# A change to a kernel

A Trainium2 kernel in raw Bass. Each change is traced through the code before it is run; then its result is given, and at the end why.

## The inputs

From the reference program:

~~~python
kernel_name = 'mk_audio_tower_d1_tok_audfeat256_r4_673788'
~~~

The reference program's inputs, by name, type and shape:

~~~text
x: float32 [64, 256, 64]
L0_tok_W_qry: float32 [64, 64]
L0_tok_W_key: float32 [64, 64]
L0_tok_v: float32 [64]
L0_tok_b: float32 [64]
L0_attn_WQ: float32 [64, 512]
L0_attn_WK: float32 [64, 512]
L0_attn_WV: float32 [64, 512]
L0_attn_Wout: float32 [512, 64]
L0_attn_bout: float32 [64]
L0_ffn_Wg: float32 [8, 64]
L0_ffn_bg: float32 [8]
L0_ffn_W1: float32 [8, 256, 64]
L0_ffn_b1: float32 [8, 256]
L0_ffn_W2: float32 [8, 64, 256]
L0_ffn_b2: float32 [8, 64]
~~~

## The kernel

This version passes the check below. Parts that the changes do not touch are left out, as marked.

~~~python
import concourse.bass as bass
import concourse.mybir as mybir
import numpy as np
from contextlib import ExitStack
F32 = mybir.dt.float32
F32R = mybir.dt.float32r
BF16 = mybir.dt.bfloat16
I32 = mybir.dt.int32
ALU = mybir.AluOpType
ACT = mybir.ActivationFunctionType
AX = mybir.AxisListType
BATCH, LENGTH, C = 64, 256, 64
WIN = 9
TOKENS = LENGTH - WIN + 1
HALF = TOKENS // 2
PAIR = 2 * TOKENS
HEADS, HP = 8, 4
# ... lines 18 to 21 left out
PADDED = 4 * QUARTER
# ... lines 23 to 25 left out
GLANCE, WINDOW, GRAM, PEAK, ATTEND = "glance", "window", "gram", "peak", "attend"
SETTLE, MIX = "settle", "mix"
LAG = {GLANCE: 0, WINDOW: 1, GRAM: 1, PEAK: 2, ATTEND: 2, SETTLE: 3, MIX: 4}
TURNS = PAIRS + LAG[MIX]
STEADY = LAG[MIX]
# ... lines 31 to 39 stand in the diff
TOK_ORDER = [("sc", WINDOW), ("scn", WINDOW), ("mt", PEAK), ("et", WINDOW), ("rp", WINDOW), ("agg", WINDOW),
             ("hn", WINDOW), ("nst", WINDOW), ("xt", GLANCE), ("kq", GLANCE)]
MID_ORDER = [("op", SETTLE), ("h2n", SETTLE), ("n2st", SETTLE), ("gate", SETTLE), ("gaten", SETTLE)]
CONSTS = {}
# ... lines 44 to 51 left out
class Turn:
    def __init__(self, c, j=None):
        self.c, self.j = c, j
    def ago(self, n):
        return Turn(self.c - n, self.j)
    def value(self, per, plus):
        if self.j is None:
            return per * self.c + plus
        return self.j * (2 * per) + (per * self.c + plus)
    def pair(self, stage):
        return Turn(self.c - LAG[stage], self.j)
# ... lines 63 to 67 left out
    def rounds(self, per, plus):
        if self.j is None:
            return per * (self.c // 2) + plus
        return self.j * per + (per * (self.c // 2) + plus)
class Ring:
    def __init__(self, nc, ctx, name, order, slots, banks):
        self.order, self.slots, self.banks = order, slots, banks
        self.filled = [ctx.enter_context(nc.semaphore(f"{name}_filled{n}")) for n in range(slots)]
        self.drained = [ctx.enter_context(nc.semaphore(f"{name}_drained{n}")) for n in range(slots)]
    def use(self, step, turn):
        names = [s for s, _ in self.order]
        if turn.j is None:
            n = sum(Turn(c).active(stage) for c in range(turn.c) for _, stage in self.order)
            n += sum(turn.active(stage) for _, stage in self.order[:names.index(step)])
            return n % self.slots, n // self.slots
        start = sum(Turn(c).active(stage) for c in range(STEADY) for _, stage in self.order)
        n = start + len(names) * (turn.c - STEADY) + names.index(step)
        return n % self.slots, turn.j * (2 * len(names) // self.slots) + n // self.slots
def hold(eng, sem, value):
    if not isinstance(value, int) or value > 0:
        eng.wait_ge(sem, value)
def hi_half(ap):
    return ap.bitcast(BF16).rearrange("p (n two) -> p n two", two=2)[:, :, 1]
def audio_tower(nc, io):
    ctx = ExitStack()
    with ctx:
        def sb(name, shape, dt=F32):
            return ctx.enter_context(nc.sbuf_tensor(name, shape, dt))
        def sem(name):
            return ctx.enter_context(nc.semaphore(name))
        const = sb("const", [128, CONST_KEPT])
        key_w = sb("key_w", [128, 128])
        qry_w = sb("qry_w", [128, 128])
# ... lines 101 to 108 stand in the diff
        g_wlo = sb("g_wlo", [128, 128], F32R)
        g_b = sb("g_b", [128, 1])
        w1_hi = sb("w1_hi", [128, EXPERTS * HID], F32R)
# ... lines 112 to 125 left out
        wt = sb("wt", [128, PADDED])
        band = sb("band", [128, 2, 2, 128])
        ht = sb("ht", [128, 2, TOKENS])
        stat = sb("stat", [HALF, 2, 8, 4])
# ... lines 130 to 141 stand in the diff
        rden = sb("rden", [128, TOKENS])
        pick = sb("pick", [128, 8, 128], BF16)
        room = sb("room", [128, 4, 8, C])
        room_flat = room[:, :, :, :].rearrange("p q e c -> p (q e c)")
        utn = room_flat[:, 0:2 * HP * TOKENS].rearrange("p (b h s) -> p b h s", b=2, h=HP)
        yw = room[0:HALF]
        h2t = sb("h2t", [128, TOKENS])
# ... lines 149 to 163 left out
        psum = ctx.enter_context(nc.psum_tensor("psum", [128, 8, 512], F32))
        big = Ring(nc, ctx, "big", BIG_ORDER, 2, 2)
        sums = Ring(nc, ctx, "sums", SUM_ORDER, 2, 1)
        tok = Ring(nc, ctx, "tok", TOK_ORDER, 1, 1)
        mid = Ring(nc, ctx, "mid", MID_ORDER, 1, 1)
        def big_ps(slot):
            return psum[:, 2 * slot:2 * slot + 2, :]
        def sum_ps(slot):
            return psum[:, 4 + slot, :]
        tok_ps, mid_ps = psum[:, 6, :], psum[:, 7, :]
        def cst(name, rows=128):
            a, b = CONSTS[name]
            return const[0:rows, a:b]
        ident = cst("ident")
        wq_in = prob[0:64, 0, 0:512]
# ... lines 179 to 185 stand in the diff
        w1_in = hid[:, 0:3, :, :].rearrange("p a b n -> p (a b n)")[:, 0:EXPERTS * HID]
        zeroed = sem("zeroed")
        loaded = sem("loaded")
        w_mapped_pe = sem("w_mapped_pe")
        w_mapped = sem("w_mapped")
        x_loaded = [sem("x_loaded0"), sem("x_loaded1")]
        t_summed = sem("t_summed")
        tanh_done = sem("tanh_done")
        s_shifted = sem("s_shifted")
# ... lines 195 to 206 stand in the diff
        gate_shifted = sem("gate_shifted")
        gate_exped = sem("gate_exped")
        comb_ready = sem("comb_ready")
        y_summed = sem("y_summed")
        out_ready = sem("out_ready")
        out_stored = [sem("out_stored0"), sem("out_stored1")]
        dve_step = sem("dve_step")
# ... lines 214 to 229 left out
        def _(sp):
            sp.dma_start(const[:, :], io["const"][:, 0:CONST_KEPT]).then_inc(first_loaded, 16)
            sp.wait_ge(zeroed, 1)
            for w, name in ((key_w, "W_key"), (qry_w, "W_qry")):
                for b in range(2):
                    sp.dma_start(w[64 * b:64 * b + 64, 64 * b:64 * b + 64], io[name]).then_inc(first_loaded, 16)
            def set_up():
# ... lines 237 to 246 left out
                sp.wait_ge(zeroed, 2)
                for to, of in loads:
                    sp.dma_start(to, of).then_inc(loaded, 16)
# ... lines 250 to 254 left out
            def run(turn):
                if turn.active(GLANCE):
                    p = turn.pair(GLANCE)
                    if turn.j is not None or p.c >= 2:
                        sp.wait_ge(tok.filled[0], tok.use("agg", turn.ago(1))[1] + 1)
                    for b in range(2):
                        sp.dma_start(xin[:, p.buf, :, b, :],
                                     dram(x_v, p)[:, :, :, b, :].rearrange("a p l c -> p (a l) c")
                                     ).then_inc(x_loaded[p.buf], 16)
                if turn.active(PEAK):
# ... lines 265 to 272 stand in the diff
                    for par in range(2):
                        row = 64 * par + C - 1
                        sp.dma_start(den[8 * par:8 * par + 8, :],
                                     ut[row:row + 1, :, :, :].rearrange("o b h s -> o (b h) s")
                                     ).then_inc(den_loaded[p.buf], 16)
                if turn.active(MIX):
                    p = turn.pair(MIX)
                    sp.wait_ge(out_ready, p.value(1, 1))
# ... lines 281 to 285 left out
            for n in range(2):
                sp.wait_ge(out_stored[n], 32 * (PAIRS // 2))
        @block.gpsimd
        def _(pool):
            def expert_sum(turn):
                p = turn.pair(MIX)
                for half in range(2):
                    slot, n = big.use(f"yn{half}", turn)
                    pool.wait_ge(big.drained[slot], n + 1)
                    q = yw[:, 2 * half:2 * half + 2]
                    step = p.value(8, 4 * half)
                    for i, width in enumerate((4, 2, 1)):
                        nc.gpsimd.tensor_tensor(q[:, :, 0:width, :], q[:, :, 0:width, :],
                                                q[:, :, width:2 * width, :], ALU.add).then_inc(y_summed, 1)
# ... lines 300 to 302 left out
                    last = nc.gpsimd.tensor_tensor(res[:, p.buf, 2 * half:2 * half + 2, :], q[:, :, 0, :],
# ... lines 304 to 306 left out
                    else:
                        last.then_inc(out_ready, 1)
                        pool.wait_ge(out_ready, p.value(1, 1))
                        pool.sem_inc(y_summed, 1)
            def query_plus_key(turn):
                p = turn.pair(GLANCE)
                slot, n = tok.use("kq", turn)
                pool.wait_ge(tok.drained[slot], n + 1)
                if turn.active(WINDOW):
                    pool.wait_ge(tok.filled[0], tok.use("sc", turn)[1] + 1)
                rows = PADDED // WIN
                q = kq[:, 1, 0:PADDED].rearrange("p (a e) -> p a e", e=WIN)
                k = kq[:, 0, 0:PADDED + WIN].rearrange("p (a e) -> p a e", e=WIN)
                for r in range(WIN):
                    t = tanh[:, r, :].rearrange("p (a e) -> p a e", e=WIN)
                    last = nc.gpsimd.tensor_tensor(t[:, :, 0:r + 1], q[:, :, 0:r + 1],
# ... lines 323 to 336 left out
        def _(act):
            act.wait_ge(loaded, 16 * N_LOADS)
            def relu(turn, e):
# ... lines 340 to 351 left out
                last.then_inc(big.drained[slot], 1)
            def expert_out(turn, ep):
# ... lines 354 to 358 left out
                nc.scalar.activation(yt[:, ep, :], sum_ps(slot)[:, 0:PAIR], ACT.Identity,
                                     bias=b2[:, ep:ep + 1]).then_inc(sums.drained[slot], 1)
            def scores_exp(turn, i):
# ... lines 362 to 367 left out
                nc.scalar.activation(prob[0:HALF, i % 4, :].rearrange("p (k n) -> p k n", k=2),
                                     big_ps(slot)[0:HALF, :, 0:PAIR], ACT.Exp).then_inc(big.drained[slot], 1)
            def attn_sums(turn, i):
                slot, n = sums.use(f"av{i}", turn)
                if i % 2 == 0 and turn.active(SETTLE):
                    s, m = big.use(f"rb{i // 2}", turn)
                    act.wait_ge(big.drained[s], m + 1)
# ... lines 375 to 377 left out
                nc.scalar.activation(ut[:, i // 2, 2 * (i % 2):2 * (i % 2) + 2, :],
                                     sum_ps(slot)[:, 0:PAIR].rearrange("p (k n) -> p k n", k=2), ACT.Copy
                                     ).then_inc(sums.drained[slot], 1)
                if i == HP - 1:
                    s, m = sums.use("av2", turn)
                    act.wait_ge(sums.drained[s], m + 1)
                    act.wait_ge(sums.drained[slot], n + 1)
                    act.sem_inc(ut_done, 1)
            def window_exp(turn):
                act.wait_ge(s_shifted, turn.pair(WINDOW).value(1, 1))
                nc.scalar.activation(sexp[:, :, :], sexp[:, :, :], ACT.Exp).then_inc(s_exped, 1)
            def residual(turn):
# ... lines 390 to 393 left out
                nc.scalar.activation(h2[:, p.buf, :, :].rearrange("p q c -> p (q c)"),
                                     mid_ps[0:HALF, 0:4 * C], ACT.Copy).then_inc(mid.drained[slot], 1)
            def norm1_cols(turn):
# ... lines 397 to 402 left out
                nc.scalar.activation(nst[:, p.buf, :], tok_ps[:, 0:PAIR], ACT.Copy).then_inc(tok.drained[slot], 1)
            def norm2_cols(turn):
                p = turn.pair(SETTLE)
                slot, n = mid.use("n2st", turn)
                if turn.j is not None or p.c >= 2:
                    s, m = big.use("l1_7", turn.ago(1))
                    act.wait_ge(big.filled[s], m + 1)
                act.wait_ge(mid.filled[slot], n + 1)
                nc.scalar.activation(n2st[:, p.buf, :], mid_ps[:, 0:PAIR], ACT.Copy).then_inc(mid.drained[slot], 1)
            def gate_bias(turn):
                slot, n = mid.use("gate", turn)
                act.wait_ge(mid.filled[slot], n + 1)
                nc.scalar.activation(gt[:, :], mid_ps[:, 0:PAIR], ACT.Identity, bias=g_b[:, :]
                                     ).then_inc(mid.drained[slot], 1)
# ... lines 417 to 431 stand in the diff
                nc.scalar.activation(t, t, ACT.Tanh, bias=tok_b[:, :]).then_inc(tanh_done, 1)
            def maxima(turn):
# ... lines 434 to 440 stand in the diff
            def run(turn):
                win, glance, gram, peak = (turn.active(s) for s in (WINDOW, GLANCE, GRAM, PEAK))
                attend, settle, mix = turn.active(ATTEND), turn.active(SETTLE), turn.active(MIX)
# ... lines 444 to 459 left out
                attend and scores_exp(turn, 4)
                attend and scores_exp(turn, 5)
                attend and attn_sums(turn, 0)
# ... lines 463 to 478 stand in the diff
                attend and attn_sums(turn, 3)
            turns(act, run)
        @block.vector
        def _(dve):
            count = {"base": 0, "n": 0}
            def link(ins):
                count["n"] += 1
                ins.then_inc(dve_step, 1)
                dve.wait_ge(dve_step, count["base"] + count["n"])
            V = nc.vector
            V.memset(key_w[:, :], 0.0)
            V.memset(qry_w[:, :], 0.0).then_inc(zeroed, 1)
            for t in (wt[:, :], rden[:, :], xt[:, :], kq[:, :, :], sc[:, :], sn[:, :, :], g_w, g_b[:, :]):
                V.memset(t, 0.0)
            V.memset(nn[:, :, :, C - 1:C], 1.0).then_inc(zeroed, 1)
            dve.wait_ge(zeroed, 2)
            dve.wait_ge(first_loaded, 16 * FIRST_LOADS)
            def set_up():
                dve.wait_ge(loaded, 16 * N_LOADS)
                of = cst("pick").rearrange("p (k par o) -> p k par o", par=2, o=1)
                V.tensor_copy(pick[:, :, :].rearrange("p k (par c) -> p k par c", par=2),
                              of.broadcast_to([128, 8, 2, C]))
                V.tensor_scalar(vplace[:, :, :], vplace[:, :, :], tok_v[:, 0:1], None,
                                ALU.mult).then_inc(w_mapped, 1)
                for hi, lo, of in ((w1_hi, w1_lo, w1_in), (g_whi, g_wlo, g_w)):
                    link(V.tensor_copy(hi[:, :], of))
                    V.tensor_tensor(lo[:, :], of, hi[:, :], ALU.subtract).then_inc(w_mapped, 1)
                dve.wait_ge(w_mapped_pe, 1)
                V.tensor_copy(wq_map[:, :, :, :], psum[:, 0, 0:HP * C].rearrange("p (h o c) -> p h o c", h=HP, o=1)
                              .broadcast_to([128, HP, 2, C]))
                V.tensor_copy(wkv_map[:, :, :, :].rearrange("p k h c -> p (k h c)"), psum[:, 1, 0:2 * HP * C]
                              ).then_inc(w_mapped, 1)
# ... lines 511 to 528 stand in the diff
                link(V.tensor_scalar(s[:, 1, :], s[:, 0, :], -1.0 / C, None, ALU.mult))
                ins = V.tensor_tensor(c, src, s[:, 1, :].rearrange("p (q o) -> p q o", o=1)
                                      .broadcast_to([HALF, 4, C]), ALU.add)
                if freed is None:
                    link(ins)
                else:
                    ins.then_inc(freed[0], 1)
                    dve.wait_ge(freed[0], freed[1])
                link(V.tensor_tensor(q, c, c, ALU.mult))
                link(V.tensor_reduce(s[:, 2, :], q, AX.X, ALU.add))
                link(V.tensor_scalar(s[:, 2, :], s[:, 2, :], 1.0 / C, EPS, ALU.mult, ALU.add))
                v, y, t = s[:, 2, :], s[:, 3, :], s[:, 4, :]
                link(V.tensor_single_scalar(y.bitcast(I32), v.bitcast(I32), 1, ALU.logical_shift_right))
                link(V.tensor_scalar(y.bitcast(I32), y.bitcast(I32), -1.0, float(RSQRT_GUESS), ALU.mult, ALU.add))
                for _ in range(3):
# ... lines 544 to 551 stand in the diff
                    ins = V.tensor_tensor(t[32 * n + 32:32 * n + 32 + rows, :], whole, hi_half(whole), ALU.subtract)
                    if n == 0:
                        link(ins)
                return ins
            def invert(turn):
                p = turn.pair(SETTLE)
                dve.wait_ge(den_loaded[p.buf], p.rounds(32, 32))
                if turn.j is not None or p.c >= 1:
# ... lines 560 to 563 left out
            def normalise(turn, b):
                if b == 0:
                    hold(dve, out_ready, turn.pair(MIX).value(1, 0))
                    if turn.j is not None or turn.pair(SETTLE).c >= 1:
                        dve.wait_ge(mid.filled[0], mid.use("op", turn.ago(1))[1] + 1)
                slot, n = big.use(f"rb{b}", turn)
                dve.wait_ge(big.filled[slot], n + 1)
                V.tensor_tensor(utn[:, b, :, :].rearrange("p (k r) s -> p k (r s)", k=2), big_ps(slot)[:, :, 0:PAIR],
                                ut[:, b, :, :].rearrange("p (k r) s -> p k (r s)", k=2), ALU.mult
                                ).then_inc(big.drained[slot], 1)
            def weigh(turn, half):
# ... lines 575 to 580 left out
                dve.wait_ge(comb_ready, p.value(1, 1))
                dve.wait_ge(big.filled[slot], n + 1)
                V.tensor_tensor(yw[:, 2 * half:2 * half + 2].rearrange("p q e c -> p (q e) c"),
                                big_ps(slot)[0:HALF].rearrange("p k (e c) -> p (k e) c", c=C),
                                comb[:, p.buf, 2 * half:2 * half + 2, :].rearrange("p q (e o) -> p (q e) o", o=1)
                                .broadcast_to([HALF, 16, C]), ALU.mult).then_inc(big.drained[slot], 1)
            def row_max(turn, i):
                four, b, st = i // 4, i // 2 % 2, i % 2
                slot, n = big.use(f"mx{i}", turn)
# ... lines 590 to 597 stand in the diff
                dve.wait_ge(tok.filled[slot], n + 1)
                V.tensor_copy(to, of).then_inc(tok.drained[slot], 1)
            def softmax_shift(turn):
                slot, n = tok.use("scn", turn)
                dve.wait_ge(tok.filled[slot], n + 1)
                s = (tok_ps[0:QUARTER, 0:128].rearrange("p (j m) -> p j m", m=32)[:, :, 0:2 * WIN]
                     .rearrange("p j (b r) -> p j b r", b=2))
                link(V.tensor_reduce(smax[:, :].rearrange("p (j b) -> p j b", b=2), s, AX.X, ALU.max))
                V.tensor_tensor(sexp[:, :, :].rearrange("p (j b) r -> p j b r", b=2), s,
                                smax[:, :].rearrange("p (j b o) -> p j b o", b=2, o=1)
                                .broadcast_to([QUARTER, 4, 2, WIN]), ALU.subtract).then_inc(tok.drained[slot], 1)
                dve.wait_ge(tok.drained[slot], n + 1)
                dve.sem_inc(s_shifted, 1)
            def softmax_norm(turn):
                dve.wait_ge(s_exped, turn.pair(WINDOW).value(1, 1))
                link(V.tensor_reduce(ssum[:, :], sexp[:, :, :], AX.X, ALU.add))
                link(V.reciprocal(srec[:, :], ssum[:, :]))
                V.tensor_tensor(sn[0:QUARTER, :, 0:2 * WIN].rearrange("p j (b r) -> p j b r", b=2),
                                sexp[:, :, :].rearrange("p (j b) r -> p j b r", b=2),
                                srec[:, :].rearrange("p (j b o) -> p j b o", b=2, o=1)
                                .broadcast_to([QUARTER, 4, 2, WIN]), ALU.mult).then_inc(s_normed, 1)
            def window_pieces(turn):
                if turn.j is not None or turn.pair(WINDOW).c >= 1:
                    dve.wait_ge(tok.filled[0], tok.use("rp", turn.ago(1))[1] + 1)
                slot, n = tok.use("et", turn)
                dve.wait_ge(tok.filled[slot], n + 1)
                V.tensor_copy(wt[0:32, :], tok_ps[0:32, 0:PADDED]).then_inc(tok.drained[slot], 1)
                dve.wait_ge(tok.drained[slot], n + 1)
                pieces(wt, 32).then_inc(w_split, 1)
            def band_weights(turn):
                slot, n = tok.use("rp", turn)
                dve.wait_ge(tok.filled[slot], n + 1)
                V.tensor_tensor(band[:, :, :, :].rearrange("p b t w -> p b (t w)"),
                                tok_ps[:, 0:512].rearrange("p (b w) -> p b w", b=2),
                                cst("band").rearrange("p (o w) -> p o w", o=1).broadcast_to([128, 2, 256]),
                                ALU.mult).then_inc(tok.drained[slot], 1)
            def residual(turn):
                slot, n = mid.use("op", turn)
                dve.wait_ge(mid.filled[slot], n + 1)
                V.scalar_tensor_tensor(h2t[:, :], mid_ps[:, 0:TOKENS], o_bias[:, 0:1],
                                       ht[:, turn.pair(SETTLE).buf, :], ALU.add, ALU.add
                                       ).then_inc(mid.drained[slot], 1)
            def window_out(turn):
                if turn.active(SETTLE):
                    slot, n = mid.use("op", turn)
                    dve.wait_ge(mid.drained[slot], n + 1)
                tok_copy(turn, "agg", ht[:, turn.pair(WINDOW).buf, :], tok_ps[:, 0:TOKENS])
            def norm1(turn):
                p = turn.pair(WINDOW)
                slot, n = tok.use("hn", turn)
                dve.wait_ge(tok.filled[slot], n + 1)
                if turn.j is not None or p.c >= 2:
# ... lines 650 to 661 stand in the diff
                dve.wait_ge(mid.drained[slot], n + 1)
                layer_norm(1, h2[:, p.buf], n2, C)
                if turn.j is not None or p.c >= 1:
                    dve.wait_ge(mid.filled[0], mid.use("n2st", turn.ago(1))[1] + 1)
                link(V.tensor_copy(n2hl[:, :, 0:C], n2[:, :, :]))
                V.tensor_tensor(n2hl[:, :, C:2 * C], n2[:, :, :], n2hl[:, :, 0:C], ALU.subtract
                                ).then_inc(n2_split, 1)
            def gate_scores(turn):
                slot, n = mid.use("gaten", turn)
                dve.wait_ge(mid.filled[slot], n + 1)
                V.tensor_copy(lg[:, :, :], mid_ps[0:HALF, :].rearrange("p (q e) -> p q e", q=4)[:, :, 0:EXPERTS]
                              ).then_inc(mid.drained[slot], 1)
                dve.wait_ge(mid.drained[slot], n + 1)
                link(V.tensor_reduce(gmax[:, :], lg[:, :, :], AX.X, ALU.max))
                V.tensor_tensor(gexp[:, :, :], lg[:, :, :], gmax[:, :].rearrange("p (q o) -> p q o", o=1)
                                .broadcast_to([HALF, 4, EXPERTS]), ALU.subtract).then_inc(gate_shifted, 1)
            def gate_top2(turn):
# ... lines 679 to 688 left out
                link(V.tensor_tensor(beats[:, :, :, :], duel[:, :, :, :],
                                     duel[:, :, :, :].rearrange("p q e f -> p q f e"), ALU.subtract))
                link(V.tensor_reduce(rank[:, :, :], beats[:, :, :, :], AX.X, ALU.add))
                link(V.tensor_tensor(rank[:, :, :], rank[:, :, :],
                                     cst("rankmax", HALF).rearrange("p (o e) -> p o e", o=1)
                                     .broadcast_to([HALF, 4, EXPERTS]), ALU.is_lt))
                dve.wait_ge(gate_exped, p.value(1, 1))
                link(V.tensor_tensor(rank[:, :, :], rank[:, :, :], gexp[:, :, :], ALU.mult))
                link(V.tensor_reduce(gmax[:, :], rank[:, :, :], AX.X, ALU.add))
# ... lines 698 to 709 stand in the diff
            def run(turn):
                win, glance, gram = turn.active(WINDOW), turn.active(GLANCE), turn.active(GRAM)
                settle, mix = turn.active(SETTLE), turn.active(MIX)
                win and tok_copy(turn, "sc", sc[:, 0:QUARTER], tok_ps[:, 0:QUARTER])
# ... lines 714 to 719 left out
                win and band_weights(turn)
                settle and residual(turn)
                win and window_out(turn)
# ... lines 723 to 730 stand in the diff
                mix and weigh(turn, 0)
                mix and weigh(turn, 1)
# ... lines 733 to 740 stand in the diff
                gram and row_max(turn, 6)
                gram and row_max(turn, 7)
                settle and gate_top2(turn)
# ... lines 744 to 760 left out
        def _(pe):
            mm = nc.tensor.matmul
            pe.wait_ge(zeroed, 2)
            pe.wait_ge(first_loaded, 16 * FIRST_LOADS)
            def set_up():
                pe.wait_ge(loaded, 16 * N_LOADS)
                for k, w in enumerate((wq_in, wk_in, wv_in)):
                    for hp in range(HP):
                        at = hp * C if k == 0 else ((k - 1) * HP + hp) * C
# ... lines 770 to 772 left out
            def set_up_products():
                pe.wait_ge(w_mapped, 4)
                for par in range(2):
                    r = slice(64 * par, 64 * par + 64)
                    for hp in range(HP):
                        at = slice(hp * C, hp * C + C)
# ... lines 779 to 782 left out
            def flip(out, of, last=None):
                rows = of.shape[0]
                return nc.tensor.transpose(out, of, ident[0:rows, 0:rows])
            def free(ring, step, turn):
                slot, n = ring.use(step, turn)
                hold(pe, ring.drained[slot], n)
                return slot
            def ln_cols(q):
                at = (q % 2) * TOKENS + (q // 2) * HALF
                return slice(at, at + HALF)
            def inverses(turn, b):
                if b == 0:
                    pe.wait_ge(den_inverted, turn.pair(SETTLE).value(1, 1))
# ... lines 796 to 800 left out
            def layer1(turn, e):
                p = turn.pair(MIX)
                if e == 0:
                    pe.wait_ge(mid.drained[0], mid.use("n2st", turn.ago(1))[1] + 1)
                slot = free(big, f"l1_{e}", turn)
                for c in range(2):
                    at = slice((2 * e + c) * 128, (2 * e + c + 1) * 128)
# ... lines 808 to 811 left out
            def layer2(turn, ep):
                for e in (2 * ep, 2 * ep + 1):
                    s, m = big.use(f"l1_{e}", turn)
                    pe.wait_ge(big.drained[s], m + 1)
# ... lines 816 to 822 left out
            def yn(turn, half):
                if half == 0:
                    for ep in (2, 3):
                        s, m = sums.use(f"l2_{ep}", turn)
                        pe.wait_ge(sums.drained[s], m + 1)
                slot = free(big, f"yn{half}", turn)
                for b in range(2):
                    for ep in range(EP):
                        last = flip(big_ps(slot)[0:HALF, b, 128 * ep:128 * ep + 128], yt[:, ep, ln_cols(2 * half + b)])
                last.then_inc(big.filled[slot], 1)
            def score(turn, i):
                p = turn.pair(ATTEND)
                b, four, tt = i // 4, i // 2 % 2, i % 2
                keys = slice(b * TOKENS + tt * HALF, b * TOKENS + (tt + 1) * HALF)
# ... lines 837 to 850 stand in the diff
                b = i // 2
                for tt in range(2):
                    s, m = big.use(f"s{2 * i + tt}", turn)
                    pe.wait_ge(big.drained[s], m + 1)
                slot = free(sums, f"av{i}", turn)
# ... lines 856 to 875 stand in the diff
                    pe.wait_ge(w_mapped, 1)
                pe.wait_ge(tanh_done, turn.pair(WINDOW).value(1, 1))
                free(tok, "sc", turn)
                for r in range(WIN):
                    for qt in range(4):
                        last = mm(tok_ps[32 * qt:32 * qt + 32, 0:QUARTER], vplace[:, r, :],
                                  tanh[:, r, QUARTER * qt:QUARTER * (qt + 1)], start=(r == 0), stop=(r == WIN - 1))
                last.then_inc(tok.filled[0], 1)
            def window_rows(turn):
                free(tok, "scn", turn)
                flip(tok_ps[:, 0:128], sc[:, :]).then_inc(tok.filled[0], 1)
            def window_weights(turn):
                pe.wait_ge(s_normed, turn.pair(WINDOW).value(1, 1))
# ... lines 889 to 892 left out
            def window_spread(turn):
                free(tok, "rp", turn)
                pe.wait_ge(w_split, turn.pair(WINDOW).value(1, 1))
# ... lines 896 to 916 left out
            def project(turn):
                for g in range(2):
                    s, m = big.use(f"rb{g}", turn)
                    pe.wait_ge(big.drained[s], m + 1)
                free(mid, "op", turn)
                for hp in range(HP):
                    for b in range(2):
                        last = mm(mid_ps[64 * b:64 * b + 64, 0:TOKENS], o_w[:, hp, :],
                                  utn[:, b, hp, :], start=(hp == 0), stop=(hp == HP - 1))
                last.then_inc(mid.filled[0], 1)
            def h2_rows(turn):
                free(mid, "h2n", turn)
                for half in range(2):
# ... lines 930 to 939 stand in the diff
                free(mid, "n2st", turn)
                for q in range(4):
                    last = flip(mid_ps[:, ln_cols(q)], n2hl[:, q, :].bitcast(F32))
                last.then_inc(mid.filled[0], 1)
            def gate(turn):
                free(mid, "gate", turn)
                buf = turn.pair(SETTLE).buf
                mm(mid_ps[:, 0:PAIR], g_whi[:, :], n2st[:, buf, :], start=True, stop=False)
                mm(mid_ps[:, 0:PAIR], g_wlo[:, :], n2st[:, buf, :], start=False, stop=True
                   ).then_inc(mid.filled[0], 1)
            def gate_rows(turn):
                free(mid, "gaten", turn)
# ... lines 952 to 967 stand in the diff
                pe.wait_ge(x_loaded[p.buf], p.rounds(32, 32))
                free(tok, "xt", turn)
                for lt in range(2):
                    last = flip(tok_ps[:, 128 * lt:128 * lt + 128],
                                xin[:, p.buf, lt, :, :].rearrange("p b c -> p (b c)"))
                last.then_inc(tok.filled[0], 1)
            def keys_queries(turn):
                free(tok, "kq", turn)
                mm(tok_ps[:, 0:LENGTH], key_w[:, :], xt[:, 0:LENGTH], start=True, stop=True)
                mm(tok_ps[:, LENGTH:2 * LENGTH], qry_w[:, :], xt[:, WIN // 2:WIN // 2 + LENGTH],
                   start=True, stop=True).then_inc(tok.filled[0], 1)
            def maxima(turn):
                for i in (6, 7):
                    s, m = big.use(f"mx{i}", turn.ago(1))
                    pe.wait_ge(big.drained[s], m + 1)
# ... lines 983 to 989 stand in the diff
                attend, settle, mix = turn.active(ATTEND), turn.active(SETTLE), turn.active(MIX)
                win and window_scores(turn)
                mix and layer1(turn, 0)
# ... lines 993 to 1017 left out
                attend and score(turn, 5)
                attend and attend_sum(turn, 1)
                win and norm1_cols(turn)
# ... lines 1021 to 1027 stand in the diff
                attend and score(turn, 6)
                glance and x_cols(turn)
                gram_on and row_max(turn, 1)
                settle and gate(turn)
                mix and yn(turn, 0)
                mix and yn(turn, 1)
                glance and keys_queries(turn)
                attend and score(turn, 7)
# ... lines 1036 to 1043 stand in the diff
                attend and attend_sum(turn, 3)
                gram_on and row_max(turn, 6)
                gram_on and row_max(turn, 7)
            turns(pe, run, set_up)
def constants():
# ... lines 1049 to 1056 left out
    row, b, lt, p = np.ogrid[0:128, 0:2, 0:2, 0:128]
    put("spread", ((row % 32 == b * WIN + (128 * lt + p) % WIN) & (row < 96)).astype(np.float32))
    row, k, par = np.ogrid[0:128, 0:8, 0:2]
# ... lines 1060 to 1067 left out
    row, r, m = np.ogrid[0:128, 0:WIN, 0:32]
# ... lines 1069 to 1096 left out
~~~

## The check

Each version is built for the chip and then run in the instruction-level simulator with its race detector on. The run must end, and the outputs must be finite and agree with the reference within bounds. A version can fail by a data race, a semaphore race, a deadlock, NaN or inf, wrong values, a read of memory that it has not written, or a refusal by the build. The simulator fills memory that was never written with NaN and refuses most reads of bytes that still belong to an earlier tile.

## Change 1, to the kernel above

~~~diff
--- before.py
+++ after.py
@@ -31,9 +31,9 @@
 LOOP_FROM, LOOP_TO = STEADY + 2, PAIRS
 BIG_ORDER = [("l1_0", MIX), ("l1_1", MIX), ("l1_2", MIX), ("l1_3", MIX), ("l1_4", MIX), ("rb0", SETTLE),
              ("rb1", SETTLE), ("l1_5", MIX), ("s0", ATTEND), ("s1", ATTEND), ("s2", ATTEND), ("s3", ATTEND),
-             ("l1_6", MIX), ("s4", ATTEND), ("s5", ATTEND), ("l1_7", MIX), ("g0", GRAM), ("g1", GRAM),
+             ("l1_6", MIX), ("s4", ATTEND), ("s5", ATTEND), ("l1_7", MIX), ("g0", GRAM),
              ("mx0", GRAM), ("s6", ATTEND), ("mx1", GRAM), ("yn0", MIX), ("yn1", MIX), ("s7", ATTEND),
-             ("mx2", GRAM), ("mx3", GRAM), ("g2", GRAM), ("g3", GRAM), ("mx4", GRAM), ("mx5", GRAM),
+             ("mx2", GRAM), ("mx3", GRAM), ("g1", GRAM), ("mx4", GRAM), ("mx5", GRAM),
              ("mx6", GRAM), ("mx7", GRAM)]
 SUM_ORDER = [("l2_0", MIX), ("l2_1", MIX), ("av0", ATTEND), ("av1", ATTEND), ("l2_2", MIX), ("l2_3", MIX),
              ("av2", ATTEND), ("av3", ATTEND)]
@@ -101,8 +101,7 @@
         tok_v = sb("tok_v", [128, 1])
         tok_b = sb("tok_b", [128, 1])
         vplace = sb("vplace", [128, WIN, 32])
-        a_hi = sb("a_hi", [128, HEADS, 2, C], F32R)
-        a_lo = sb("a_lo", [128, HEADS, 2, C], F32R)
+        a_w = sb("a_w", [128, HP, 2, C])
         o_w = sb("o_w", [128, HP, C])
         o_bias = sb("o_bias", [128, 1])
         g_whi = sb("g_whi", [128, 128], F32R)
@@ -130,12 +129,10 @@
         cen = sb("cen", [HALF, 4, C])
         sqr = sb("sqr", [HALF, 4, C])
         nn = sb("nn", [HALF, 2, 4, C])
-        nhl = sb("nhl", [HALF, 4, 2 * C], F32R)
-        nst = sb("nst", [128, 2, PAIR], F32R)
-        g_hi = sb("g_hi", [128, 2, HEADS, PAIR], F32R)
-        g_lo = sb("g_lo", [128, 2, HEADS, PAIR], F32R)
-        mx = sb("mx", [128, 2, HEADS, 2])
-        mneg = sb("mneg", [16, TOKENS], F32R)
+        nst = sb("nst", [128, 2, PAIR])
+        g = sb("g", [128, 2, HP, PAIR])
+        mx = sb("mx", [128, 2, 2, HP, 2])
+        mneg = sb("mneg", [16, TOKENS])
         prob = sb("prob", [128, 4, 4 * TOKENS])
         ut = sb("ut", [128, 2, HP, TOKENS])
         den = sb("den", [16, TOKENS])
@@ -179,7 +176,6 @@
         wk_in = prob[0:64, 1, 0:512]
         wv_in = prob[0:64, 2, 0:512]
         wo_in = prob[:, 3, 0:HP * C].rearrange("p (h c) -> p h c", h=HP)
-        a_all = ut[:, 0, :, :].rearrange("p h s -> p (h s)")[:, 0:HEADS * C]
         wq_map = room_flat[:, 0:2 * HP * C].rearrange("p (h k c) -> p h k c", h=HP, k=2)
         wkv_map = room_flat[:, 2 * HP * C:4 * HP * C].rearrange("p (k h c) -> p k h c", k=2, h=HP)
         g_w = hid[:, 3, 0, 0:128]
@@ -195,12 +191,11 @@
         s_exped = sem("s_exped")
         w_split = sem("w_split")
         s_normed = sem("s_normed")
-        n_split = sem("n_split")
+        n_ready = sem("n_ready")
         den_loaded = [sem("den_loaded0"), sem("den_loaded1")]
         ut_done = sem("ut_done")
         den_inverted = sem("den_inverted")
         first_loaded = sem("first_loaded")
-        g_hi_done = sem("g_hi_done")
         m_stored = [sem("m_stored0"), sem("m_stored1")]
         h2_ready = sem("h2_ready")
         n2_split = sem("n2_split")
@@ -265,8 +260,10 @@
                     p = turn.pair(PEAK)
                     slot, n = tok.use("mt", turn)
                     sp.wait_ge(tok.drained[slot], n + 1)
-                    sp.dma_start(g_hi[63:64, p.buf, :, :].bitcast(F32).rearrange("o h (b s) -> o (h b) s", b=2),
-                                 mneg[:, :].bitcast(F32)).then_inc(m_stored[p.buf], 16)
+                    for par in range(2):
+                        row = 64 * par + C - 1
+                        sp.dma_start(g[row:row + 1, p.buf, :, :].rearrange("o h (b s) -> o (h b) s", b=2),
+                                     mneg[8 * par:8 * par + 8, :]).then_inc(m_stored[p.buf], 16)
                 if turn.active(ATTEND):
                     p = turn.pair(ATTEND)
                     sp.wait_ge(ut_done, p.value(1, 1))
@@ -417,15 +414,15 @@
             def gate_exp(turn):
                 act.wait_ge(gate_shifted, turn.pair(SETTLE).value(1, 1))
                 nc.scalar.activation(gexp[:, :, :], gexp[:, :, :], ACT.Exp).then_inc(gate_exped, 1)
-            def gram_hi(turn, g):
+            def gram_out(turn, i):
                 p = turn.pair(GRAM)
-                slot, n = big.use(f"g{g}", turn)
-                if g == 0 and (turn.j is not None or p.c >= 2):
+                slot, n = big.use(f"g{i}", turn)
+                if i == 0 and (turn.j is not None or p.c >= 2):
                     s, m = big.use("s7", turn.ago(1))
                     act.wait_ge(big.filled[s], m + 1)
                 act.wait_ge(big.filled[slot], n + 1)
-                nc.scalar.activation(g_hi[:, p.buf, 2 * g:2 * g + 2, :], big_ps(slot)[:, :, 0:PAIR], ACT.Copy
-                                     ).then_inc(g_hi_done, 1)
+                nc.scalar.activation(g[:, p.buf, 2 * i:2 * i + 2, :], big_ps(slot)[:, :, 0:PAIR], ACT.Copy
+                                     ).then_inc(big.drained[slot], 1)
             def window_tanh(turn):
                 act.wait_ge(t_summed, turn.pair(GLANCE).value(1, 1))
                 t = tanh[:, :, :].rearrange("p r w -> p (r w)")
@@ -434,7 +431,7 @@
                 p = turn.pair(PEAK)
                 slot, n = tok.use("mt", turn)
                 if turn.j is not None or p.c >= 1:
-                    act.wait_ge(m_stored[(p.c + 1) % 2], p.ago(1).rounds(16, 16))
+                    act.wait_ge(m_stored[(p.c + 1) % 2], p.ago(1).rounds(32, 32))
                 act.wait_ge(tok.filled[slot], n + 1)
                 nc.scalar.activation(mneg[:, :], tok_ps[0:16, 0:TOKENS], ACT.Copy, scale=-1.0
                                      ).then_inc(tok.drained[slot], 1)
@@ -463,16 +460,14 @@
                 win and norm1_cols(turn)
                 attend and attn_sums(turn, 1)
                 mix and relu(turn, 7)
-                gram and gram_hi(turn, 0)
+                gram and gram_out(turn, 0)
                 mix and expert_out(turn, 2)
-                gram and gram_hi(turn, 1)
                 mix and expert_out(turn, 3)
                 settle and norm2_cols(turn)
                 attend and scores_exp(turn, 6)
                 settle and gate_bias(turn)
                 attend and scores_exp(turn, 7)
-                gram and gram_hi(turn, 2)
-                gram and gram_hi(turn, 3)
+                gram and gram_out(turn, 1)
                 glance and window_tanh(turn)
                 attend and attn_sums(turn, 2)
                 settle and gate_exp(turn)
@@ -511,18 +506,15 @@
             def set_up_products():
                 dve.wait_ge(w_mapped_pe, 2)
                 for par in range(2):
-                    last = V.tensor_scalar(a_all.rearrange("p (h k c) -> p h k c", h=HP, k=2)[:, :, par, :],
+                    last = V.tensor_scalar(a_w[:, :, par, :],
                                            psum[:, 2 + par, 0:HP * C].rearrange("p (h c) -> p h c", h=HP),
                                            ATTN_SCALE, None, ALU.mult)
-                link(last)
-                a_twice = a_all.rearrange("p (h o c) -> p h o c", o=1, c=C).broadcast_to([128, HEADS, 2, C])
-                link(V.tensor_copy(a_hi[:, :, :, :], a_twice))
-                V.tensor_tensor(a_lo[:, :, :, :], a_twice, a_hi[:, :, :, :], ALU.subtract).then_inc(w_mapped, 1)
+                last.then_inc(w_mapped, 1)
                 for par in range(2):
                     last = V.tensor_copy(o_w[64 * par:64 * par + 64, :, :].rearrange("p h c -> p (h c)"),
                                          psum[64 * par:64 * par + 64, 4 + par, 0:HP * C])
                 last.then_inc(w_mapped, 1)
-            def layer_norm(which, src, to, width, freed=None):
+            def layer_norm(which, src, to, width, freed=None, ready=None):
                 s = stat[:, which]
                 c, q = cen[:, :, :], sqr[:, :, :]
                 link(V.tensor_reduce(s[:, 0, :], src, AX.X, ALU.add))
@@ -544,8 +536,13 @@
                     link(V.scalar_tensor_tensor(t, y, -0.5, y, ALU.mult, ALU.mult))
                     link(V.tensor_tensor(t, t, v, ALU.mult))
                     link(V.scalar_tensor_tensor(y, t, 1.5, y, ALU.add, ALU.mult))
-                link(V.tensor_tensor(to[:, :, 0:width], c[:, :, 0:width],
-                                     y.rearrange("p (q o) -> p q o", o=1).broadcast_to([HALF, 4, width]), ALU.mult))
+                ins = V.tensor_tensor(to[:, :, 0:width], c[:, :, 0:width],
+                                      y.rearrange("p (q o) -> p q o", o=1).broadcast_to([HALF, 4, width]), ALU.mult)
+                if ready is None:
+                    link(ins)
+                else:
+                    ins.then_inc(ready[0], 1)
+                    dve.wait_ge(ready[0], ready[1])
             def pieces(t, rows):
                 for n in range(2):
                     whole = t[32 * n:32 * n + rows, :]
@@ -590,8 +587,8 @@
                 if i == 0 and turn.active(PEAK):
                     dve.wait_ge(tok.filled[0], tok.use("mt", turn)[1] + 1)
                 dve.wait_ge(big.filled[slot], n + 1)
-                V.tensor_reduce(mx[:, st, 4 * four:4 * four + 4, b].rearrange("p (k h) -> p k h", k=2),
-                                big_ps(slot)[:, :, 0:PAIR].rearrange("p k (h s) -> p k h s", h=2),
+                V.tensor_reduce(mx[:, st, :, 2 * four:2 * four + 2, b],
+                                big_ps(slot)[:, :, 0:PAIR].rearrange("p r (k s) -> p r k s", k=2),
                                 AX.X, ALU.max).then_inc(big.drained[slot], 1)
             def tok_copy(turn, step, to, of):
                 slot, n = tok.use(step, turn)
@@ -650,12 +647,7 @@
                     s, m = sums.use("av3", turn.ago(1))
                     dve.wait_ge(sums.filled[s], m + 1)
                 layer_norm(0, tok_ps[0:HALF, 0:4 * C].rearrange("p (q c) -> p q c", c=C), nn[:, p.buf], C - 1,
-                           freed=(tok.drained[slot], n + 1))
-                if turn.j is not None or p.c >= 1:
-                    dve.wait_ge(tok.filled[0], tok.use("nst", turn.ago(1))[1] + 1)
-                link(V.tensor_copy(nhl[:, :, 0:C], nn[:, p.buf]))
-                V.tensor_tensor(nhl[:, :, C:2 * C], nn[:, p.buf], nhl[:, :, 0:C], ALU.subtract
-                                ).then_inc(n_split, 1)
+                           freed=(tok.drained[slot], n + 1), ready=(n_ready, p.value(1, 1)))
             def norm2(turn):
                 p = turn.pair(SETTLE)
                 slot, n = mid.use("h2n", turn)
@@ -698,12 +690,6 @@
                 link(V.reciprocal(gmax[:, :], gmax[:, :]))
                 V.tensor_tensor(comb[:, p.buf], rank[:, :, :], gmax[:, :].rearrange("p (q o) -> p q o", o=1)
                                 .broadcast_to([HALF, 4, EXPERTS]), ALU.mult).then_inc(comb_ready, 1)
-            def gram_lo(turn, g):
-                p = turn.pair(GRAM)
-                slot, n = big.use(f"g{g}", turn)
-                dve.wait_ge(g_hi_done, p.value(4, g + 1))
-                V.tensor_tensor(g_lo[:, p.buf, 2 * g:2 * g + 2, :], big_ps(slot)[:, :, 0:PAIR],
-                                g_hi[:, p.buf, 2 * g:2 * g + 2, :], ALU.subtract).then_inc(big.drained[slot], 1)
             def keys_queries(turn):
                 hold(dve, t_summed, turn.pair(GLANCE).value(1, 0))
                 tok_copy(turn, "kq", kq[:, :, 0:LENGTH], tok_ps[:, 0:512].rearrange("p (k n) -> p k n", k=2))
@@ -723,8 +709,6 @@
                 win and norm1(turn)
                 turn.c == 1 and turn.j is None and set_up_products()
                 settle and norm2(turn)
-                gram and gram_lo(turn, 0)
-                gram and gram_lo(turn, 1)
                 gram and row_max(turn, 0)
                 glance and tok_copy(turn, "xt", xt[:, 0:LENGTH], tok_ps[:, 0:LENGTH])
                 gram and row_max(turn, 1)
@@ -733,8 +717,6 @@
                 glance and keys_queries(turn)
                 gram and row_max(turn, 2)
                 gram and row_max(turn, 3)
-                gram and gram_lo(turn, 2)
-                gram and gram_lo(turn, 3)
                 gram and row_max(turn, 4)
                 gram and row_max(turn, 5)
                 settle and gate_scores(turn)
@@ -837,14 +819,13 @@
                 if i == 0 and turn.pair(ATTEND).c == 0 and turn.j is None:
                     pe.wait_ge(w_mapped, 6)
                 if i == 0:
-                    pe.wait_ge(m_stored[p.buf], p.rounds(16, 16))
+                    pe.wait_ge(m_stored[p.buf], p.rounds(32, 32))
                 slot = free(big, f"s{i}", turn)
-                for k in range(2):
-                    h = 4 * four + 2 * k
-                    for g in (g_hi, g_lo):
-                        last = mm(big_ps(slot)[0:HALF, k, 0:PAIR], nst[:, p.buf, keys],
-                                  g[:, p.buf, h:h + 2, b * TOKENS:(b + 1) * TOKENS],
-                                  start=(g is g_hi), stop=(g is g_lo))
+                for par in range(2):
+                    rows = slice(64 * par, 64 * par + 64)
+                    last = mm(big_ps(slot)[0:HALF, par, 0:PAIR], nst[rows, p.buf, keys],
+                              g[rows, p.buf, 2 * four:2 * four + 2, b * TOKENS:(b + 1) * TOKENS],
+                              start=True, stop=True)
                 last.then_inc(big.filled[slot], 1)
             def attend_sum(turn, i):
                 p = turn.pair(ATTEND)
@@ -856,20 +837,23 @@
                 for tt in range(2):
                     for par in range(2):
                         last = mm(sum_ps(slot)[64 * par:64 * par + 64, 0:PAIR], nn[:, p.buf, 2 * tt + b, :],
-                                  prob[0:HALF, (2 * i + tt) % 4, :].rearrange("p (k r s) -> p k r s", k=2, r=2)[:, :, par, :],
+                                  prob[0:HALF, (2 * i + tt) % 4, par * PAIR:(par + 1) * PAIR],
                                   start=(tt == 0), stop=(tt == 1))
                 last.then_inc(sums.filled[slot], 1)
             def row_max(turn, i):
                 p = turn.pair(GRAM)
                 four, b, st = i // 4, i // 2 % 2, i % 2
                 if i % 4 == 0:
-                    pe.wait_ge(g_hi_done, p.value(4, 2 * four + 2))
+                    s, m = big.use(f"g{four}", turn)
+                    pe.wait_ge(big.drained[s], m + 1)
                 slot = free(big, f"mx{i}", turn)
-                for h in range(4):
-                    at = b * TOKENS + st * (TOKENS - 128)
-                    last = mm(big_ps(slot)[:, h // 2, TOKENS * (h % 2):TOKENS * (h % 2) + TOKENS],
-                              hi_half(g_hi[:, p.buf, 4 * four + h, at:at + 128]),
-                              hi_half(nst[:, p.buf, b * TOKENS:(b + 1) * TOKENS]), start=True, stop=True)
+                at = b * TOKENS + st * (TOKENS - 128)
+                for k in range(2):
+                    for par in range(2):
+                        rows = slice(64 * par, 64 * par + 64)
+                        last = mm(big_ps(slot)[:, par, TOKENS * k:TOKENS * k + TOKENS],
+                                  hi_half(g[rows, p.buf, 2 * four + k, at:at + 128]),
+                                  hi_half(nst[rows, p.buf, b * TOKENS:(b + 1) * TOKENS]), start=True, stop=True)
                 last.then_inc(big.filled[slot], 1)
             def window_scores(turn):
                 if turn.j is None and turn.c == 1:
@@ -930,10 +914,12 @@
                     last = flip(mid_ps[0:HALF, 128 * half:128 * half + 128], h2t[:, half * HALF:(half + 1) * HALF])
                 last.then_inc(mid.filled[0], 1)
             def norm1_cols(turn):
-                pe.wait_ge(n_split, turn.pair(WINDOW).value(1, 1))
+                p = turn.pair(WINDOW)
+                pe.wait_ge(n_ready, p.value(1, 1))
                 free(tok, "nst", turn)
                 for q in range(4):
-                    last = flip(tok_ps[:, ln_cols(q)], nhl[:, q, :].bitcast(F32))
+                    last = flip(tok_ps[:, ln_cols(q)], nn[:, p.buf, q, :].rearrange("p (o c) -> p o c", o=1)
+                                .broadcast_to([HALF, 2, C]))
                 last.then_inc(tok.filled[0], 1)
             def norm2_cols(turn):
                 pe.wait_ge(n2_split, turn.pair(SETTLE).value(1, 1))
@@ -952,16 +938,17 @@
                 for q in range(4):
                     last = flip(mid_ps[0:HALF, 128 * q:128 * (q + 1)], gt[:, ln_cols(q)])
                 last.then_inc(mid.filled[0], 1)
-            def gram(turn, g):
-                if g == 0 and turn.j is None and turn.c == 1:
+            def gram(turn, i):
+                p = turn.pair(GRAM)
+                if i == 0 and turn.j is None and turn.c == 1:
                     pe.wait_ge(w_mapped, 5)
-                if g == 0:
+                if i == 0:
                     pe.wait_ge(tok.drained[0], tok.use("nst", turn)[1] + 1)
-                slot = free(big, f"g{g}", turn)
+                slot = free(big, f"g{i}", turn)
                 for k in range(2):
-                    for w in (a_hi, a_lo):
-                        last = mm(big_ps(slot)[:, k, 0:PAIR], w[:, 2 * g + k, :, :].rearrange("p o c -> p (o c)"),
-                                  nst[:, turn.pair(GRAM).buf, :], start=(w is a_hi), stop=(w is a_lo))
+                    rows = slice(64 * k, 64 * k + 64)
+                    last = mm(big_ps(slot)[:, k, 0:PAIR], a_w[rows, 2 * i + k, :, :].rearrange("p r c -> p (r c)"),
+                              nst[rows, p.buf, :], start=True, stop=True)
                 last.then_inc(big.filled[slot], 1)
             def x_cols(turn):
                 p = turn.pair(GLANCE)
@@ -983,7 +970,7 @@
                 free(tok, "mt", turn)
                 for st in range(2):
                     at = st * (TOKENS - 128)
-                    last = flip(tok_ps[0:16, at:at + 128], mx[:, st].rearrange("p h b -> p (h b)"))
+                    last = flip(tok_ps[0:16, at:at + 128], mx[:, st].rearrange("p r h b -> p (r h b)"))
                 last.then_inc(tok.filled[0], 1)
             def run(turn):
                 win, glance, gram_on, peak = (turn.active(s) for s in (WINDOW, GLANCE, GRAM, PEAK))
@@ -1021,7 +1008,6 @@
                 mix and layer1(turn, 7)
                 gram_on and gram(turn, 0)
                 mix and layer2(turn, 2)
-                gram_on and gram(turn, 1)
                 mix and layer2(turn, 3)
                 gram_on and row_max(turn, 0)
                 settle and norm2_cols(turn)
@@ -1036,8 +1022,7 @@
                 gram_on and row_max(turn, 2)
                 settle and gate_rows(turn)
                 gram_on and row_max(turn, 3)
-                gram_on and gram(turn, 2)
-                gram_on and gram(turn, 3)
+                gram_on and gram(turn, 1)
                 attend and attend_sum(turn, 2)
                 gram_on and row_max(turn, 4)
                 gram_on and row_max(turn, 5)
~~~

### Trace

1. The diff in order.
- `BIG_ORDER`: g2 and g3 go, g1 moves after mx3.
- Buffers: `a_w`, `nst`, `g`, `mx`, `mneg` change layout or become F32; `a_hi`, `a_lo`, `nhl`, `g_hi`, `g_lo`, `a_all` go.
- Semaphores: `n_split` becomes `n_ready`; `g_hi_done` goes.
- SP: two `mneg` DMAs into rows 63 and 127 of `g`.
- ACT: `gram_out` drains the gram slot; `maxima` waits on 32s.
- DVE: `set_up_products` writes `a_w`; `layer_norm` gains `ready`; `row_max` has a new view; `gram_lo` and the `nhl` split go.
- PE: score, attend_sum, row_max, norm1_cols, gram and maxima get new operands; `run` lists change.

2. Ring arithmetic. Big had 8+2+8+4+8+2 = 32 steps and now has 30. In the loop `use` adds `turn.j * (2 * len(names) // self.slots)` = 30 per trip, and 60 steps over two slots are exactly 30 each. Does issue order match? From l1_7 PE issues g0, mx0, s6, mx1, yn0, yn1, s7, mx2, mx3, g1, mx4 to mx7, which is the new list. In a steady turn the slots alternate: s5 and g0 share one slot, l1_7 and mx0 the other.

3. Deadlock around the slots. g0 needs s5 drained: ACT runs `scores_exp(turn, 5)` well before `gram_out(turn, 0)`. mx0 needs l1_7 drained by `relu(turn, 7)`, which precedes gram_out 0, and g0 drained by gram_out 0. s6 reuses g0's slot. mx1 needs mx0 from DVE; yn0 needs s6; yn1 needs mx1; s7 needs yn0 from `weigh`; mx2 needs yn1; mx3 needs s7 from ACT; g1 needs mx2. ACT reaches gram_out 1 after gate_bias and scores_exp 7, whose PE producers are issued before g1. mx4 then waits for g1 drained. DVE runs row_max 4 and 5 before gate_scores, whose gate_rows PE issued before mx3. No cycle appears. Each gram slot still gets one drained increment, now from ACT.

4. Setup weights. `a_w[:, :, par, :]` is filled from `psum[:, 2 + par, 0:HP * C]`, all 128 partitions. `w_mapped` counts 1 for vplace, 3 after the two splits, 4 after the maps, 5 for `a_w`, 6 for `o_w`; gram waits 5 and score 0 waits 6. Only the second of two `a_w` writes increments. The Trainium skill's PSUM page calls VectorE's queue strict FIFO, and the two writes touch disjoint bytes with no read between; the `o_w` loop signals in the same form. The products that fill banks 2 and 3 are in left-out lines; `wq_map` is broadcast over a dimension of 2, consistent with both partition halves holding the same weights, as the old 128-row hi/lo contraction needed.

5. Gram geometry. For i=0, k=1: stationary `a_w[64:128, 1]` is 64 by 128, moving `nst[64:128, buf, :]` is 64 by 496, output is bank 1 of the slot. k=0 uses row tile 0 and bank 0. Could two row tiles meet in one bank? The PSUM page makes that a collision, but here bank equals row tile. Output row 64*par+c is then head par of pair 2i+k, and `g[:, p.buf, 2 * i:2 * i + 2, :]` takes the banks as pairs.

6. `nst` contents. norm1_cols transposes `nn[:, p.buf, q, :]` broadcast to [124, 2, 64]. Both halves receive the same 64 values, the constant 1.0 of column 63 landing in rows 63 and 127. The input is 3-D with a zero step, 128 elements per partition, against a [128, 124] output. Is that legal? The operand rule concerns dim 0 stepping one row, which holds; later dims are element steps. The printed lines give no reason for refusal, though the builder's shape handling is not shown. This remains an uncertainty.

7. `nn` ordering. The last norm operation does `ins.then_inc(ready[0], 1)` and DVE waits on the same count, `p.value(1, 1)`; PE waits that count. Pair 0 waits 1, pair 1 waits 2. Column 63 was set before `zeroed` reached 2, which PE awaits. Can norm1 overwrite `nn` while PE transposes it? The buffer returns two pairs later, behind `av3` of the previous turn, issued on PE after those transposes; PE matmuls complete in program order. The removed DVE wait on nst protected only `nhl`.

8. Row maxima. For i=5: four=1, b=0, st=1, at=120. Outputs lie in bank par at column 248*k, row tile par; again no bank is shared by row tiles. Both operands are bf16 high halves, 64 rows starting at the same partition. DVE reduces [128, 2, 2, 248] into `mx[:, 1, :, 2:4, 0]`, [128, 2, 2]. The shapes agree. Flattened `(r h b)` is 16 columns, rows 8*par+2*h+b.

9. `mneg` DMAs. `mneg[8 * par:8 * par + 8, :]` goes to `g[64*par+63, buf]` viewed as (h b) s, 8 by 248, which matches step 8's order. Each pair adds 32, and `p.rounds(32, 32)` gives 32, 32, 64, 64 on alternating buffers. Might a partial count satisfy a wait? Only both full completions give 32; the next DMAs on that semaphore come two pairs later, behind ACT's `maxima` wait for the intervening pair. The readers of the old rows (row_max) finished before the maximum existed.

10. Scores and sums. For i=3: b=0, four=1, tt=1. Each par contracts 64 rows into bank par, columns (pair, s), 496 wide. The row of ones multiplies -max in both halves. `scores_exp` stores bank par at `par*PAIR`, and attend_sum i=1 reads `prob[0:HALF, 3, par * PAIR:(par + 1) * PAIR]`, giving rows 64*par and columns (pair, s). ut pair index 2*(i%2)+k equals 2*four+k, so layout downstream stays the same. FP32 at 496 columns fits a bank.

11. Overwrite of `g`. gram_out 0 waits for s7 of the previous turn, which read the same buffer two pairs back; gram_out 1 follows on ACT. Every `g` row is written before row_max reads it, since PE waits on the drained count. SBUF use falls: `g` is 15,872 bytes against 63,488 for the hi and lo pair.

12. Precision. Scores become plain FP32 products; the maximum from bf16 halves only shifts the softmax, and its column sum supplies the denominator. No visible source of wrong values follows.

13. No fault survives. The riskiest new access is the broadcast transpose of `nn`; its ordering closes with `pe.wait_ge(n_ready, p.value(1, 1))`, while its acceptance by the build is the residual doubt. The forecast is a pass.

Verdict before the run: it passes the check (chance of passing: 82 in 100).

### Result

The version was refused by the build.

~~~text
AssertionError: matmul: the stationary operand (lhsT) lowers to [[512, 124], [0, 2], [1, 64]], which must be a [K, M] pattern with exactly one free dimension (got 3 dims including the partition dim); slice or rearrange lhsT so its free dims merge (the compiler back end: "RHS AP can only have one free dimension")
  line 218, in turns: run(Turn(c))
  line 1007, in run: win and norm1_cols(turn)
  line 921, in norm1_cols: last = flip(tok_ps[:, ln_cols(q)], nn[:, p.buf, q, :].rearrange("p (o c) -> p o c", o=1)
  line 767, in flip: return nc.tensor.transpose(out, of, ident[0:rows, 0:rows])
~~~

## Trying a fix

The build refuses the stationary operand of `flip` in PE `norm1_cols`. In its pattern `[[512, 124], [0, 2], [1, 64]]`, 124 is `HALF` partitions, 512 the row of `nn` (2*4*64), 64 is `C`, and `[0, 2]` comes from the added `.broadcast_to([HALF, 2, C])`. A zero step cannot merge with the unit step, so two free dimensions remain where one is allowed. Step 6 raised the shape only as a doubt. The repair must still put the same 64 values in both halves of `nst`. Two products per `q`, each with the plain `nn` slice and an identity, supply them at partitions 0 and 64; `attend_sum` already uses that stationary shape and those output halves. This spares a duplicated buffer in SBUF. The other changed stationary operands, `a_w`, `mx`, `nst` and `hi_half(g...)`, each merge to one free dimension.

~~~diff
--- before.py
+++ after.py
@@ -919,6 +919,7 @@
                 free(tok, "nst", turn)
                 for q in range(4):
-                    last = flip(tok_ps[:, ln_cols(q)], nn[:, p.buf, q, :].rearrange("p (o c) -> p o c", o=1)
-                                .broadcast_to([HALF, 2, C]))
+                    for par in range(2):
+                        last = mm(tok_ps[64 * par:64 * par + 64, ln_cols(q)], nn[:, p.buf, q, :],
+                                  ident[0:HALF, 0:HALF], start=True, stop=True)
                 last.then_inc(tok.filled[0], 1)
             def norm2_cols(turn):
~~~

Each stationary operand is now `[[512, 124], [1, 64]]`, and the eight products fill all 128 rows of the same 496 columns. Only the last one increments `tok.filled[0]`, so the counts stand. The halves share a bank through different column tiles, and nothing accumulates. FP32 products with an identity should keep the values within the bounds. The main risk is a fault in the later new accesses, such as the 64-row products, which the early refusal may have hidden. Chance of passing: 83 in 100.

The patched version passed the check.

The run confirms that the split products build and pass in the simulator; the patched version was not run on a chip. The patch removes the refused operand and keeps every other part of the change. It gives up one transpose per `q` for two plain matmuls. It does not show whether transposes would have been refused: two `flip` calls on the plain `nn` slice, one per output half, are untested.

## Why change 1 failed

The rule that decides the case comes from the message itself: a stationary operand must have exactly one free dimension after merging. A transpose is bound by it too, because its data takes the `lhsT` place. Before the change `nhl[:, q, :].bitcast(F32)` met the rule, since the hi and lo halves lay side by side as 128 adjacent columns.

On a chip. The build refuses this version, so no program exists and nothing reaches a chip.

The trace in hindsight. Step 6 reached the right line and asked "Is that legal?", then answered with a rule about something else: "The operand rule concerns dim 0 stepping one row, which holds; later dims are element steps." That settles how partitions are addressed. It leaves open how many free dims a stationary operand may have. The step never said which matmul operand the data becomes, though the Trainium skill's TensorE page gives `out = in.T @ identity` for a transpose, which puts `in` in the `lhsT` place.

The printed code hinted at the limit. The new `a_w[rows, 2 * i + k, :, :].rearrange("p r c -> p (r c)")` and `mx[:, st].rearrange("p r h b -> p (r h b)")` are flattened before they become stationary, while a multi-dim pattern such as `g[rows, p.buf, 2 * four:2 * four + 2, b * TOKENS:(b + 1) * TOKENS]` is a moving operand.

Step 13 named this access as the riskiest and left its acceptance by the build as the residual doubt, yet said "No fault survives" and forecast a pass. The `n_ready` wait that it cites concerns order and not legality. The patched version passed with the ring order, the counts and the 64-row products of the change as they were.

To carry over. When a transpose or matmul gains a broadcast or rearranged operand, decide whether it is the stationary one and write out its [step, count] list: its free dims must merge into one, and a zero-step repeat in front of a longer run does not.
